# Giving the broadcast id rows for the lookups more places, and reordering transposes and PSUM evacuations around the tile boundaries

A Trainium2 kernel in raw Bass, reviewed for correctness before it was run.

## The reference

~~~python
import numpy as np
import jax
import jax.numpy as jnp
def _softmax(x, axis=-1):
    return jax.nn.softmax(x, axis=axis)
def _gelu(x):
    return jax.nn.gelu(x, approximate=True)
def _silu(x):
    return jax.nn.silu(x)
def _sigmoid(x):
    return jax.nn.sigmoid(x)
def _layernorm(x, axis=-1, eps=1e-05):
    m = jnp.mean(x, axis=axis, keepdims=True)
    v = jnp.var(x, axis=axis, keepdims=True)
    return (x - m) / jnp.sqrt(v + eps)
def _scatter_add(tgt, idx, src, axis=0):
    return tgt.at[idx].add(src)
def _segment_sum(src, seg, n):
    return jax.ops.segment_sum(src, seg, n)
kernel_name = 'mk_dlrm_tower_d1_rec_r8_9914cb'
def setup_inputs(seed: int=0):
    np.random.seed(seed)
    _w = jnp.asarray
    def _rec_inputs():
        import jax
        import jax.numpy as jnp
        _tk = jax.random.key(seed)
        ids = jnp.stack([jax.random.randint(jax.random.fold_in(_tk, 200 + f), (512,), 0, v, jnp.int32) for f, v in enumerate([1250, 12500, 1250, 1000, 1250, 1250, 125000, 12500, 1250, 1000, 1000, 1250, 1000, 12500, 12500, 12500, 12500, 1250, 12500, 12500, 1250, 1250, 1000, 1250, 1250, 1000])], axis=1)
        tbl_0 = 0.05 * jax.random.normal(jax.random.fold_in(_tk, 500 + 0), (1250, 128), jnp.float32)
        tbl_1 = 0.05 * jax.random.normal(jax.random.fold_in(_tk, 500 + 1), (12500, 128), jnp.float32)
        tbl_2 = 0.05 * jax.random.normal(jax.random.fold_in(_tk, 500 + 2), (1250, 128), jnp.float32)
        tbl_3 = 0.05 * jax.random.normal(jax.random.fold_in(_tk, 500 + 3), (1000, 128), jnp.float32)
        tbl_4 = 0.05 * jax.random.normal(jax.random.fold_in(_tk, 500 + 4), (1250, 128), jnp.float32)
        tbl_5 = 0.05 * jax.random.normal(jax.random.fold_in(_tk, 500 + 5), (1250, 128), jnp.float32)
        tbl_6 = 0.05 * jax.random.normal(jax.random.fold_in(_tk, 500 + 6), (125000, 128), jnp.float32)
        tbl_7 = 0.05 * jax.random.normal(jax.random.fold_in(_tk, 500 + 7), (12500, 128), jnp.float32)
        tbl_8 = 0.05 * jax.random.normal(jax.random.fold_in(_tk, 500 + 8), (1250, 128), jnp.float32)
        tbl_9 = 0.05 * jax.random.normal(jax.random.fold_in(_tk, 500 + 9), (1000, 128), jnp.float32)
        tbl_10 = 0.05 * jax.random.normal(jax.random.fold_in(_tk, 500 + 10), (1000, 128), jnp.float32)
        tbl_11 = 0.05 * jax.random.normal(jax.random.fold_in(_tk, 500 + 11), (1250, 128), jnp.float32)
        tbl_12 = 0.05 * jax.random.normal(jax.random.fold_in(_tk, 500 + 12), (1000, 128), jnp.float32)
        tbl_13 = 0.05 * jax.random.normal(jax.random.fold_in(_tk, 500 + 13), (12500, 128), jnp.float32)
        tbl_14 = 0.05 * jax.random.normal(jax.random.fold_in(_tk, 500 + 14), (12500, 128), jnp.float32)
        tbl_15 = 0.05 * jax.random.normal(jax.random.fold_in(_tk, 500 + 15), (12500, 128), jnp.float32)
        tbl_16 = 0.05 * jax.random.normal(jax.random.fold_in(_tk, 500 + 16), (12500, 128), jnp.float32)
        tbl_17 = 0.05 * jax.random.normal(jax.random.fold_in(_tk, 500 + 17), (1250, 128), jnp.float32)
        tbl_18 = 0.05 * jax.random.normal(jax.random.fold_in(_tk, 500 + 18), (12500, 128), jnp.float32)
        tbl_19 = 0.05 * jax.random.normal(jax.random.fold_in(_tk, 500 + 19), (12500, 128), jnp.float32)
        tbl_20 = 0.05 * jax.random.normal(jax.random.fold_in(_tk, 500 + 20), (1250, 128), jnp.float32)
        tbl_21 = 0.05 * jax.random.normal(jax.random.fold_in(_tk, 500 + 21), (1250, 128), jnp.float32)
        tbl_22 = 0.05 * jax.random.normal(jax.random.fold_in(_tk, 500 + 22), (1000, 128), jnp.float32)
        tbl_23 = 0.05 * jax.random.normal(jax.random.fold_in(_tk, 500 + 23), (1250, 128), jnp.float32)
        tbl_24 = 0.05 * jax.random.normal(jax.random.fold_in(_tk, 500 + 24), (1250, 128), jnp.float32)
        tbl_25 = 0.05 * jax.random.normal(jax.random.fold_in(_tk, 500 + 25), (1000, 128), jnp.float32)
        _rk = jax.random.fold_in(_tk, 7)
        r_dense_x = -0.000514642 + 1.00011 * jax.random.normal(jax.random.fold_in(_rk, 101), (512, 128), jnp.float32)
        W_top1 = 0.0456912 * jax.random.normal(jax.random.fold_in(_tk, 801), (479, 512), jnp.float32)
        W_top2 = 0.0441942 * jax.random.normal(jax.random.fold_in(_tk, 802), (512, 256), jnp.float32)
        W_top3 = 0.0625 * jax.random.normal(jax.random.fold_in(_tk, 803), (256, 1), jnp.float32)
        b_top1 = jnp.zeros((512,), jnp.float32)
        b_top2 = jnp.zeros((256,), jnp.float32)
        return (r_dense_x, ids, tbl_0, tbl_1, tbl_2, tbl_3, tbl_4, tbl_5, tbl_6, tbl_7, tbl_8, tbl_9, tbl_10, tbl_11, tbl_12, tbl_13, tbl_14, tbl_15, tbl_16, tbl_17, tbl_18, tbl_19, tbl_20, tbl_21, tbl_22, tbl_23, tbl_24, tbl_25, W_top1, b_top1, W_top2, b_top2, W_top3)
    r_dense_x, ids, tbl_0, tbl_1, tbl_2, tbl_3, tbl_4, tbl_5, tbl_6, tbl_7, tbl_8, tbl_9, tbl_10, tbl_11, tbl_12, tbl_13, tbl_14, tbl_15, tbl_16, tbl_17, tbl_18, tbl_19, tbl_20, tbl_21, tbl_22, tbl_23, tbl_24, tbl_25, W_top1, b_top1, W_top2, b_top2, W_top3 = _rec_inputs()
    def _L0_rec_setup():
        import jax, jax.numpy as jnp
        import numpy as np
        F = 26
        D = 128
        B = 2048
        _TRIU_I, _TRIU_J = np.triu_indices(F + 1, k=1)
        _TRIU_I = jnp.asarray(_TRIU_I)
        _TRIU_J = jnp.asarray(_TRIU_J)
        key = jax.random.key(seed)
        k1, k2 = jax.random.split(key)
        sparse_x = jax.random.normal(k1, (B, F, D), dtype=jnp.float32)
        dense_x = jax.random.normal(k2, (B, D), dtype=jnp.float32)
        return {'sparse_x': sparse_x, 'dense_x': dense_x}
    _L0_rec_all = _L0_rec_setup()
    _L0_rec_in = {k: v for k, v in _L0_rec_all.items() if k in ()}
    del _L0_rec_all
    return {'r_dense_x': r_dense_x, 'ids': ids, 'tbl_0': tbl_0, 'tbl_1': tbl_1, 'tbl_2': tbl_2, 'tbl_3': tbl_3, 'tbl_4': tbl_4, 'tbl_5': tbl_5, 'tbl_6': tbl_6, 'tbl_7': tbl_7, 'tbl_8': tbl_8, 'tbl_9': tbl_9, 'tbl_10': tbl_10, 'tbl_11': tbl_11, 'tbl_12': tbl_12, 'tbl_13': tbl_13, 'tbl_14': tbl_14, 'tbl_15': tbl_15, 'tbl_16': tbl_16, 'tbl_17': tbl_17, 'tbl_18': tbl_18, 'tbl_19': tbl_19, 'tbl_20': tbl_20, 'tbl_21': tbl_21, 'tbl_22': tbl_22, 'tbl_23': tbl_23, 'tbl_24': tbl_24, 'tbl_25': tbl_25, 'W_top1': W_top1, 'b_top1': b_top1, 'W_top2': W_top2, 'b_top2': b_top2, 'W_top3': W_top3}
def reference(r_dense_x, ids, tbl_0, tbl_1, tbl_2, tbl_3, tbl_4, tbl_5, tbl_6, tbl_7, tbl_8, tbl_9, tbl_10, tbl_11, tbl_12, tbl_13, tbl_14, tbl_15, tbl_16, tbl_17, tbl_18, tbl_19, tbl_20, tbl_21, tbl_22, tbl_23, tbl_24, tbl_25, W_top1, b_top1, W_top2, b_top2, W_top3):
    import jax
    import jax.numpy as jnp
    def _L0_rec_ref(sparse_x, dense_x):
        import jax, jax.numpy as jnp
        import numpy as np
        F = 26
        D = 128
        B = 2048
        _TRIU_I, _TRIU_J = np.triu_indices(F + 1, k=1)
        _TRIU_I = jnp.asarray(_TRIU_I)
        _TRIU_J = jnp.asarray(_TRIU_J)
        combined = jnp.concatenate([sparse_x, dense_x[:, None, :]], axis=1)
        interact = jnp.einsum('bfd,bgd->bfg', combined, combined)
        return interact[:, _TRIU_I, _TRIU_J]
    e = jnp.stack([tbl_0[ids[:, 0]], tbl_1[ids[:, 1]], tbl_2[ids[:, 2]], tbl_3[ids[:, 3]], tbl_4[ids[:, 4]], tbl_5[ids[:, 5]], tbl_6[ids[:, 6]], tbl_7[ids[:, 7]], tbl_8[ids[:, 8]], tbl_9[ids[:, 9]], tbl_10[ids[:, 10]], tbl_11[ids[:, 11]], tbl_12[ids[:, 12]], tbl_13[ids[:, 13]], tbl_14[ids[:, 14]], tbl_15[ids[:, 15]], tbl_16[ids[:, 16]], tbl_17[ids[:, 17]], tbl_18[ids[:, 18]], tbl_19[ids[:, 19]], tbl_20[ids[:, 20]], tbl_21[ids[:, 21]], tbl_22[ids[:, 22]], tbl_23[ids[:, 23]], tbl_24[ids[:, 24]], tbl_25[ids[:, 25]]], axis=1)
    z = _L0_rec_ref(e, r_dense_x)
    z = z.reshape(z.shape[0], -1)
    h = jnp.concatenate([z, r_dense_x], axis=1)
    h = jnp.maximum(h @ W_top1 + b_top1, 0.0)
    h = jnp.maximum(h @ W_top2 + b_top2, 0.0)
    y = h @ W_top3
    return y
_drawn_inputs = setup_inputs
def setup_inputs(seed=0):
    import zlib
    import numpy as np
    out = dict(_drawn_inputs(seed))
    spreads = {'b_top1': (0.0, 0.1), 'b_top2': (0.0, 0.1)}
    factors = {}
    for name, (base, spread) in spreads.items():
        noise = np.random.default_rng([zlib.crc32(name.encode()), seed]).standard_normal(out[name].shape)
        drawn = base * np.exp(spread * noise) if base else spread * noise
        out[name] = jnp.asarray(drawn.astype(out[name].dtype))
    for name, factor in factors.items():
        out[name] = (out[name] * factor).astype(out[name].dtype)
    return out
~~~

## The kernel before

This version passed the check below.

~~~python
from contextlib import ExitStack
import concourse.bass as bass
from concourse import mybir
F32 = mybir.dt.float32
F32R = mybir.dt.float32r
I32 = mybir.dt.int32
ALU = mybir.AluOpType
ACT = mybir.ActivationFunctionType
P = 128
TILES = 4
BATCH = TILES * P
FIELDS = 26
SLOTS = FIELDS + 1
D = 128
VOCAB = [1250, 12500, 1250, 1000, 1250, 1250, 125000, 12500, 1250, 1000, 1000, 1250, 1000,
         12500, 12500, 12500, 12500, 1250, 12500, 12500, 1250, 1250, 1000, 1250, 1250, 1000]
LOOK_FIELDS = [3, 9, 10, 12, 22, 25, 0, 2, 4, 5]
GATHER_FIELDS = [f for f in range(FIELDS) if f not in LOOK_FIELDS]
NL = len(LOOK_FIELDS)
NG = len(GATHER_FIELDS)
DENSE = NL
SLOT_FIELDS = LOOK_FIELDS + [FIELDS] + GATHER_FIELDS
CHUNKS = [-(-VOCAB[f] // P) for f in LOOK_FIELDS]
MAX_CHUNKS = max(CHUNKS)
CHUNK_KINDS = sorted(set(CHUNKS))
COUPLES = NL // 2
STEPS = [CHUNKS[2 * j] for j in range(COUPLES)]
STEP0 = [sum(STEPS[:j]) for j in range(COUPLES + 1)]
RING = 7
ACT_COUPLES = [1, 2, 3]
DVE_STEPS = [STEPS[j] - (j in ACT_COUPLES) for j in range(COUPLES)]
DVE_STEP0 = [sum(DVE_STEPS[:j]) for j in range(COUPLES + 1)]
ACT_STEP0 = [STEP0[j] - DVE_STEP0[j] for j in range(COUPLES + 1)]
WIDE_HELD = 2
FIRST_COPIED = 8
COPY_CHUNKS = 8
HEAD_STEPS = 4
LEAD_STEPS = 3
assert all(CHUNKS[2 * j] == CHUNKS[2 * j + 1] for j in range(COUPLES))
ARENA = 58
PLACE = [0, 8, 16, 24, 32, 40, 48, 0, 10, 20]
FREED_BY = [None] * 7 + [0, 1, 1]
for _i in range(7, NL):
    _last = max(f for f in range(7) if PLACE[f] < PLACE[_i] + CHUNKS[_i] and PLACE[_i] < PLACE[f] + CHUNKS[f])
    assert FREED_BY[_i] == _last // 2
GROUP = 4
NGROUPS = NG // GROUP
H1 = 512
H2 = 256
N1 = H1 // P
N2 = H2 // P
HALF = N1 // 2
JQ = P // 4
QB = JQ // 2
PACKS = [
    (16, 0, [(1, 0, 11), (0, 1, 16)]),
    (8, 0, [(1, 0, 8), (0, 1, 8)]),
    (4, 0, [(8, 8, 3), (1, 0, 4), (0, 1, 4)]),
    (24, 16, [(1, 0, 3), (0, 1, 8)]),
    (2, 0, [(4, 4, 6), (1, 0, 2), (0, 1, 2)]),
    (1, 0, [(2, 2, 13)]),
    (26, 24, [(0, 1, 2)]),
]
PACK_ENDS = [0, 2, 6]
DOTS = [(16, 11, 1), (4, 12, 3), (1, 3, len(PACKS))]
def pack_order():
    order = []
    for g0, f0, dims in PACKS:
        box = [(f0, g0)]
        for step_g, step_f, count in dims:
            box = [(f + n * step_f, g + n * step_g) for f, g in box for n in range(count)]
        order += box
    return order
PAIRS = SLOTS * (SLOTS - 1) // 2
assert sorted(pack_order()) == [(f, g) for f in range(SLOTS) for g in range(f + 1, SLOTS)]
PAIR_CHUNKS = -(-PAIRS // P)
def pack_count(dims):
    n = 1
    for _, _, count in dims:
        n *= count
    return n
for _c, _end in enumerate(PACK_ENDS):
    assert sum(pack_count(dims) for _, _, dims in PACKS[:_end + 1]) >= min(PAIRS, (_c + 1) * P)
def turn_index(t, g):
    return 1 + t * NGROUPS + g
def build(nc, ids_gather, ids_look, x, tables, looks, w1, b1, w2, b2, w3, out):
    with ExitStack() as ctx:
        def sb(name, shape, dt=F32):
            return ctx.enter_context(nc.sbuf_tensor(name, shape, dt))
        def sem(name):
            return ctx.enter_context(nc.semaphore(name))
        ident = sb("ident", [P, P])
        zeros = sb("zeros", [P, P])
        row_ids = sb("row_ids", [P, len(CHUNK_KINDS), MAX_CHUNKS])
        minus_ids = sb("minus_ids", [P, len(CHUNK_KINDS), MAX_CHUNKS])
        ids_rows = sb("ids_rows", [P, TILES * NG], I32)
        ids_wide = sb("ids_wide", [P, WIDE_HELD, 2 * BATCH], I32)
        with nc.sbuf_tensor("table", [P, ARENA, D], F32) as table:
            pass
        low = sb("low", [P, ARENA, D], F32R)
        high = sb("high", [P, ARENA, D], F32R)
        onehot = sb("onehot", [P, RING, 2 * BATCH], F32R)
        rows = sb("rows", [P, TILES * NG, D])
        x_rows = sb("x_rows", [P, TILES, D])
        dense = sb("dense", [P, BATCH])
        vecs = sb("vecs", [P, BATCH // 2, SLOTS, 2])
        dots = sb("dots", [P, SLOTS, 32])
        pairs = sb("pairs", [P, PAIR_CHUNKS * P])
        pairs_t = sb("pairs_t", [P, PAIR_CHUNKS, P])
        w1_sb = sb("w1_sb", [P, PAIR_CHUNKS + 1, H1])
        w2_sb = sb("w2_sb", [P, N1, H2])
        w3_sb = sb("w3_sb", [P, N2])
        b1_sb = sb("b1_sb", [P, N1])
        b2_sb = sb("b2_sb", [P, N2])
        h1 = sb("h1", [P, N1, P])
        h2 = sb("h2", [P, N2, P])
        y = x_rows[0:1, :, :].rearrange("p t d -> p (t d)")
        turn_ps = ctx.enter_context(nc.psum_tensor("turn_ps", [P, 2, 512], F32))
        gram_ps = ctx.enter_context(nc.psum_tensor("gram_ps", [P, 2, 512], F32))
        look_ps = ctx.enter_context(nc.psum_tensor("look_ps", [P, 4, 512], F32))
        ids_landed = sem("ids_landed")
        wide_landed = [sem(f"wide_landed{j}") for j in range(COUPLES)]
        head_landed = [sem(f"head_landed{i}") for i in range(2)]
        high_head = sem("high_head")
        low_head = sem("low_head")
        table_landed = [sem(f"table_landed{i}") for i in range(NL)]
        x_landed, w1_landed, w2_landed, small_landed = sem("x_landed"), sem("w1_landed"), sem("w2_landed"), sem("small_landed")
        rows_landed = [[sem(f"rows_landed{t}_{g}") for g in range(NGROUPS)] for t in range(TILES)]
        blank = sem("blank")
        consts_ready = sem("consts_ready")
        zeros_ready = sem("zeros_ready")
        high_ready = sem("high_ready")
        high_copied = sem("high_copied")
        low_ready = sem("low_ready")
        hot_ready = sem("hot_ready")
        hot_act = sem("hot_act")
        minus_ready = sem("minus_ready")
        apart_ready = sem("apart_ready")
        step_used = sem("step_used")
        look_saved = sem("look_saved")
        last_look_saved = sem("last_look_saved")
        turned = sem("turned")
        turn_saved = sem("turn_saved")
        gram_done = sem("gram_done")
        dots_ready = sem("dots_ready")
        pairs_packed = sem("pairs_packed")
        pairs_turned = sem("pairs_turned")
        pairs_saved = [sem("pairs_saved_act"), sem("pairs_saved_dve")]
        h1_done = sem("h1_done")
        h1_saved = [sem("h1_saved_dve"), sem("h1_saved_act")]
        h2_done = sem("h2_done")
        h2_saved = [sem("h2_saved_dve"), sem("h2_saved_act")]
        y_done = sem("y_done")
        y_saved = sem("y_saved")
        out_landed = sem("out_landed")
        def part(arena, i):
            return arena[:, PLACE[i]:PLACE[i] + CHUNKS[i], :]
        def copied(i):
            return (gram_ps, turn_ps)[i % 2][:].rearrange("p b (k d) -> p (b k) d", d=D)[:, 0:min(CHUNKS[i], COPY_CHUNKS), :]
        def head(arena, i):
            return part(arena, i)[:, 0:HEAD_STEPS, :]
        def rest(arena, i):
            return part(arena, i)[:, HEAD_STEPS:, :]
        def kind(j):
            return CHUNK_KINDS.index(STEPS[j])
        def h1_cols(n):
            return look_ps[:, 2 + n // HALF, (n % HALF) * P:(n % HALF + 1) * P]
        def turned_pairs(c):
            return look_ps[:, 1 - c % 2, (2 + c // 2) * P:(3 + c // 2) * P]
        def tile_vecs(t, slots):
            return vecs[:, t * P // 2:(t + 1) * P // 2, slots, :]
        block = ctx.enter_context(nc.Block())
        @block.sync
        def _(sp):
            def wide_dma(j):
                if j >= WIDE_HELD:
                    sp.wait_ge(hot_ready, DVE_STEP0[j - WIDE_HELD + 1])
                    if j - WIDE_HELD in ACT_COUPLES:
                        sp.wait_ge(hot_act, ACT_STEP0[j - WIDE_HELD + 1])
                sp.dma_start(ids_wide[:, j % WIDE_HELD, :],
                             ids_look[j * 2 * BATCH:(j + 1) * 2 * BATCH].rearrange("(o n) -> o n", o=1)
                             .to_broadcast([P, 2 * BATCH])).then_inc(wide_landed[j], 16)
            def table_dma(i):
                if FREED_BY[i] is not None:
                    sp.wait_ge(step_used, STEP0[FREED_BY[i] + 1])
                sp.dma_start(part(table, i), looks[i].rearrange("(p k) d -> p k d", p=P)
                             ).then_inc(table_landed[i], 16)
            sp.dma_start(ids_rows[:], ids_gather).then_inc(ids_landed, 16)
            wide_dma(0)
            for i in range(2):
                sp.dma_start(head(table, i), looks[i].rearrange("(p k) d -> p k d", p=P)[:, 0:HEAD_STEPS, :]
                             ).then_inc(head_landed[i], 16)
            for i in range(2):
                sp.dma_start(rest(table, i), looks[i].rearrange("(p k) d -> p k d", p=P)[:, HEAD_STEPS:, :]
                             ).then_inc(table_landed[i], 16)
            wide_dma(1)
            table_dma(2)
            table_dma(3)
            sp.dma_start(x_rows[:], x.rearrange("(t p) d -> p t d", p=P)).then_inc(x_landed, 16)
            table_dma(4)
            table_dma(5)
            table_dma(6)
            wide_dma(2)
            table_dma(7)
            wide_dma(3)
            table_dma(8)
            table_dma(9)
            wide_dma(4)
            sp.dma_start(w1_sb[:].rearrange("p c n -> p (c n)"), w1).then_inc(w1_landed, 16)
            sp.dma_start(b1_sb[:], b1).then_inc(small_landed, 16)
            sp.dma_start(b2_sb[:], b2).then_inc(small_landed, 16)
            sp.dma_start(w3_sb[:], w3).then_inc(small_landed, 16)
            sp.dma_start(w2_sb[:], w2.rearrange("(n p) m -> p n m", p=P)).then_inc(w2_landed, 16)
            sp.wait_ge(y_saved, TILES)
            sp.dma_start(out.rearrange("b o -> o b"), y).then_inc(out_landed, 16)
            sp.wait_ge(out_landed, 16)
        @block.gpsimd
        def _(pool):
            for n, chunks in enumerate(CHUNK_KINDS):
                nc.gpsimd.iota(row_ids[:, n, 0:chunks], pattern=[[1, chunks]], base=0, channel_multiplier=chunks,
                               allow_small_or_imprecise_dtypes=True).then_inc(consts_ready, 1)
            nc.gpsimd.memset(ident[:], 0.0).then_inc(blank, 1)
            pool.wait_ge(blank, 1)
            nc.gpsimd.affine_select(out=ident[:], in_=ident[:], compare_op=ALU.not_equal, fill=1.0, base=0,
                                    pattern=[[-1, P]], channel_multiplier=1).then_inc(consts_ready, 1)
            pool.wait_ge(ids_landed, 16)
            for t in range(TILES):
                for i in range(NG):
                    nc.gpsimd.indirect_dma_start(
                        rows[:, t * NG + i, :], None, tables[GATHER_FIELDS[i]],
                        bass.IndirectOffsetOnAxis(ap=ids_rows[:, t * NG + i:t * NG + i + 1], axis=0)
                    ).then_inc(rows_landed[t][i // GROUP], 16)
        @block.tensor
        def _(pe):
            part_of_code = ExitStack()
            def go_on(name):
                part_of_code.close()
                part_of_code.enter_context(nc.body(name, valid_engines=[mybir.EngineType.PE]))
            def hop(name):
                pe.br(f"{name}_pad")
                go_on(f"{name}_back")
            def pad(name):
                pe.br(f"{name}_over")
                go_on(f"{name}_pad")
                pe.wait_ge(zeros_ready, 1)
                pe.br(f"{name}_back")
                go_on(f"{name}_over")
            def look_up(j):
                if j >= 2:
                    pe.wait_ge(look_saved, j - 1)
                head = HEAD_STEPS if j == 0 else LEAD_STEPS
                order = [(f, name, k) for name in ("high", "low") for f in range(2) for k in range(head)]
                if j > 0:
                    order[:2 * head] = [(f, "high", k) for k in range(head) for f in range(2)]
                order += [(f, name, k) for k in range(head, STEPS[j]) for f in range(2) for name in ("high", "low")]
                for f, name, k in order:
                    i = 2 * j + f
                    if f == 0 and name == "high":
                        if k < DVE_STEPS[j]:
                            pe.wait_ge(hot_ready, DVE_STEP0[j] + k + 1)
                        else:
                            pe.wait_ge(hot_act, ACT_STEP0[j + 1])
                    if j == 0 and k == 0:
                        pe.wait_ge(high_head if name == "high" else low_head, i + 1)
                    if k == (HEAD_STEPS if j == 0 else 0):
                        pe.wait_ge(high_ready if name == "high" else low_ready, i + 1)
                    weights = part(high if name == "high" else low, i)[:, k, :]
                    mm = nc.tensor.matmul(look_ps[:, j % 2 * 2 + f, :], weights,
                                          onehot[:, (STEP0[j] + k) % RING, f * BATCH:(f + 1) * BATCH],
                                          start=(name == "high" and k == 0),
                                          stop=(name == "low" and k == STEPS[j] - 1))
                    if f == 1 and name == "low":
                        mm.then_inc(step_used, 1)
                    if j == COUPLES - 1 and f == 1 and name == "low" and k % 2 == 1 and k < 2 * NGROUPS:
                        turn(0, k // 2)
                    if j == COUPLES - 1 and f == 1 and name == "low" and k == STEPS[j] - 2:
                        hop("tile0")
            def turn_x():
                pe.wait_ge(x_landed, 16)
                for i in range(TILES):
                    mm = nc.tensor.transpose(turn_ps[:, 0, i * P:(i + 1) * P], x_rows[:, i, :], ident[:])
                mm.then_inc(turned, 1)
            def turn(t, g):
                n = turn_index(t, g)
                pe.wait_ge(turn_saved, n - 1)
                pe.wait_ge(rows_landed[t][g], 16 * GROUP)
                for i in range(GROUP):
                    mm = nc.tensor.transpose(turn_ps[:, n % 2, i * P:(i + 1) * P],
                                             rows[:, t * NG + g * GROUP + i, :], ident[:])
                mm.then_inc(turned, 1)
            def gram(t, b, pad_at=None):
                if b == 0:
                    pe.wait_ge(turn_saved, turn_index(t, NGROUPS - 1) + 1)
                    if t > 0:
                        pe.wait_ge(dots_ready, t * len(DOTS))
                for q in range(QB):
                    if q == pad_at:
                        pad(f"gram{t}_{b}")
                    for j in range(4):
                        s = t * P + j * JQ + b * QB + q
                        v = vecs[:, s // 2, :, s % 2]
                        mm = nc.tensor.matmul(gram_ps[32 * j:32 * j + SLOTS, b, q * SLOTS:(q + 1) * SLOTS],
                                              v, v, start=True, stop=True)
                if b == 1:
                    mm.then_inc(gram_done, 1)
            def layer1_dense(t, n0=0, n1=N1):
                if t > 0:
                    pe.wait_ge(h1_saved[0], t * HALF)
                    pe.wait_ge(h1_saved[1], t * HALF)
                for n in range(n0, n1):
                    nc.tensor.matmul(h1_cols(n), w1_sb[:, PAIR_CHUNKS, n * P:(n + 1) * P],
                                     dense[:, t * P:(t + 1) * P], start=(n % HALF == 0), stop=False,
                                     skip_group_check=True)
            def turn_pairs(t, c):
                pe.wait_ge(pairs_packed, t * PAIR_CHUNKS + c + 1)
                if c == 1 and t > 0:
                    pe.wait_ge(y_saved, t)
                if c == 2:
                    pe.wait_ge(pairs_saved[0], t * 2 + 1)
                nc.tensor.transpose(turned_pairs(c), pairs[:, c * P:(c + 1) * P], ident[:]).then_inc(pairs_turned, 1)
            def layer1_pairs(t, c, n0=0, n1=N1):
                if c < 2:
                    pe.wait_ge(pairs_saved[0], t * 2 + c + 1)
                else:
                    pe.wait_ge(pairs_saved[1], t + 1)
                for n in range(n0, n1):
                    mm = nc.tensor.matmul(h1_cols(n), w1_sb[:, c, n * P:(n + 1) * P],
                                          pairs_t[:, c, :], start=False, stop=(c == PAIR_CHUNKS - 1),
                                          skip_group_check=True)
                    if c == PAIR_CHUNKS - 1 and n % HALF == HALF - 1:
                        mm.then_inc(h1_done, 1)
            def layer2(t, m):
                for n in range(N1):
                    if m == 0:
                        pe.wait_ge(h1_saved[n // HALF], t * HALF + n % HALF + 1)
                    mm = nc.tensor.matmul(look_ps[:, m, 0:P], w2_sb[:, n, m * P:(m + 1) * P],
                                          h1[:, n, :], start=(n == 0), stop=(n == N1 - 1))
                mm.then_inc(h2_done, 1)
            def layer2_both(t):
                for n in range(N1):
                    pe.wait_ge(h1_saved[n // HALF], t * HALF + n % HALF + 1)
                    for m in range(N2):
                        mm = nc.tensor.matmul(look_ps[:, m, 0:P], w2_sb[:, n, m * P:(m + 1) * P],
                                              h1[:, n, :], start=(n == 0), stop=(n == N1 - 1))
                        if n == N1 - 1:
                            mm.then_inc(h2_done, 1)
            def layer3(t):
                if t > 0:
                    pe.wait_ge(y_saved, t)
                for m in range(N2):
                    pe.wait_ge(h2_saved[m], t + 1)
                    mm = nc.tensor.matmul(look_ps[0:1, 0, P:2 * P], w3_sb[:, m:m + 1], h2[:, m, :],
                                          start=(m == 0), stop=(m == N2 - 1))
                mm.then_inc(y_done, 1)
            def keep_clock(count):
                for _ in range(count):
                    nc.tensor.matmul(look_ps[:, 2, 0:4 * SLOTS], zeros[:], zeros[:, 0:4 * SLOTS],
                                     start=True, stop=True)
            pe.wait_ge(zeros_ready, 1)
            keep_clock(12)
            pe.wait_ge(wide_landed[0], 16)
            keep_clock(3)
            pe.wait_ge(head_landed[0], 16)
            keep_clock(2)
            look_up(0)
            pe.wait_ge(consts_ready, len(CHUNK_KINDS) + 1)
            turn_x()
            for j in range(1, COUPLES):
                look_up(j)
            turn(1, 0)
            pe.wait_ge(look_saved, COUPLES)
            pe.wait_ge(last_look_saved, 1)
            gram(0, 0)
            pad("tile0")
            turn(1, 1)
            hop("pairs0")
            gram(0, 1)
            pe.wait_ge(w1_landed, 16)
            layer1_dense(0)
            pad("pairs0")
            turn(1, 2)
            turn(1, 3)
            turn_pairs(0, 0)
            turn_pairs(0, 1)
            layer1_pairs(0, 0)
            turn_pairs(0, 2)
            layer1_pairs(0, 1)
            layer1_pairs(0, 2)
            gram(1, 0)
            pe.wait_ge(w2_landed, 16)
            layer2(0, 0)
            layer2(0, 1)
            gram(1, 1)
            turn(2, 0)
            layer1_dense(1)
            layer3(0)
            hop("gram2_0")
            turn_pairs(1, 0)
            turn_pairs(1, 1)
            turn(2, 1)
            layer1_pairs(1, 0)
            turn_pairs(1, 2)
            turn(2, 2)
            layer1_pairs(1, 1)
            layer1_pairs(1, 2)
            turn(2, 3)
            pad("gram2_0")
            layer2(1, 0)
            hop("gram2_1")
            gram(2, 0)
            pad("gram2_1")
            layer2(1, 1)
            gram(2, 1)
            layer1_dense(2)
            layer3(1)
            turn(3, 0)
            turn_pairs(2, 0)
            turn_pairs(2, 1)
            layer1_pairs(2, 0)
            turn_pairs(2, 2)
            layer1_pairs(2, 1)
            hop("gram3_0")
            layer1_pairs(2, 2)
            turn(3, 1)
            layer2(2, 0)
            layer2(2, 1)
            turn(3, 2)
            layer3(2)
            hop("gram3_1")
            turn(3, 3)
            gram(3, 0, pad_at=QB // 2)
            gram(3, 1, pad_at=QB // 2)
            layer1_dense(3, 0, N1 - 1)
            turn_pairs(3, 0)
            layer1_dense(3, N1 - 1, N1)
            layer1_pairs(3, 0, 0, HALF)
            turn_pairs(3, 1)
            layer1_pairs(3, 0, HALF, N1)
            turn_pairs(3, 2)
            layer1_pairs(3, 1)
            layer1_pairs(3, 2)
            layer2_both(3)
            layer3(3)
            pe.br("tensor_end")
            part_of_code.close()
            nc.switch_bb("tensor_end")
        @block.vector
        def _(dve):
            copy = nc.vector.tensor_copy
            def subtract(out, a, b):
                return nc.vector.tensor_tensor(out, a, b, ALU.subtract)
            def make_low(i):
                if i < FIRST_COPIED:
                    dve.wait_ge(high_ready, i + 1)
                    subtract(part(low, i), part(table, i), part(high, i).bitcast(F32)).then_inc(low_ready, 1)
                    return
                dve.wait_ge(high_copied, i - FIRST_COPIED + 1)
                n = min(CHUNKS[i], COPY_CHUNKS)
                ins = subtract(part(low, i)[:, 0:n, :], part(table, i)[:, 0:n, :], copied(i))
                if n < CHUNKS[i]:
                    ins = subtract(part(low, i)[:, n:, :], part(table, i)[:, n:, :], part(high, i)[:, n:, :].bitcast(F32))
                ins.then_inc(low_ready, 1)
            def make_hot(j, k):
                if k == 0:
                    dve.wait_ge(wide_landed[j], 16)
                q = STEP0[j] + k
                if q >= RING:
                    dve.wait_ge(step_used, q - RING + 1)
                nc.vector.tensor_scalar(onehot[:, q % RING, :], ids_wide[:, j % WIDE_HELD, :],
                                        row_ids[:, kind(j), k:k + 1], None, ALU.is_equal).then_inc(hot_ready, 1)
            def pack(t):
                dve.wait_ge(gram_done, t + 1)
                done = at = 0
                for piece, (first, count, until) in enumerate(DOTS):
                    products = gram_ps[:, :, 0:QB * SLOTS].rearrange("p h (q g) -> p g h q", g=SLOTS)
                    nc.vector.transpose(dots[:, first:first + count, :], products[:, first:first + count]
                                        ).then_inc(dots_ready, 1)
                    dve.wait_ge(dots_ready, t * len(DOTS) + piece + 1)
                    for m in range(done, until):
                        g, f, dims = PACKS[m]
                        n = pack_count(dims)
                        src = bass.AP(tensor=dots[:].tensor, offset=g * 32 + f,
                                      ap=[[SLOTS * 32, P]] + [[32 * step_g + step_f, count]
                                                              for step_g, step_f, count in dims])
                        names = "abc"[:len(dims)]
                        dst = pairs[:, at:at + n]
                        if len(dims) > 1:
                            dst = dst.rearrange(f"p ({' '.join(names)}) -> p {' '.join(names)}",
                                                **{a: d[2] for a, d in zip(names, dims)})
                        ins = copy(dst, src)
                        if m in PACK_ENDS:
                            ins.then_inc(pairs_packed, 1)
                        at += n
                    done = until
            def save_pairs(t):
                dve.wait_ge(pairs_turned, (t + 1) * PAIR_CHUNKS)
                copy(pairs_t[:, 2, :], turned_pairs(2)).then_inc(pairs_saved[1], 1)
            def save_h1(t):
                dve.wait_ge(h1_done, t * 2 + 1)
                for n in range(HALF):
                    nc.vector.tensor_scalar(h1[:, n, :], h1_cols(n), b1_sb[:, n:n + 1],
                                            0.0, ALU.add, ALU.max).then_inc(h1_saved[0], 1)
            def save_h2(t):
                dve.wait_ge(h2_done, t * 2 + 1)
                nc.vector.tensor_scalar(h2[:, 0, :], look_ps[:, 0, 0:P], b2_sb[:, 0:1], 0.0, ALU.add,
                                        ALU.max).then_inc(h2_saved[0], 1)
            nc.vector.memset(zeros[:], 0.0).then_inc(zeros_ready, 1)
            nc.vector.memset(pairs[:, PAIRS:], 0.0)
            dve.wait_ge(consts_ready, len(CHUNK_KINDS))
            for n, chunks in enumerate(CHUNK_KINDS):
                nc.vector.tensor_scalar(minus_ids[:, n, 0:chunks], row_ids[:, n, 0:chunks], -1.0, None, ALU.mult
                                        ).then_inc(minus_ready, 1)
            for k in range(HEAD_STEPS):
                make_hot(0, k)
            for i in range(2):
                dve.wait_ge(high_head, i + 1)
                subtract(head(low, i), head(table, i), head(high, i).bitcast(F32)).then_inc(low_head, 1)
            make_hot(0, HEAD_STEPS)
            for i in range(2):
                dve.wait_ge(high_ready, i + 1)
                subtract(rest(low, i), rest(table, i), rest(high, i).bitcast(F32)).then_inc(low_ready, 1)
            for k in range(HEAD_STEPS + 1, STEPS[0]):
                make_hot(0, k)
            for j in range(1, COUPLES):
                make_hot(j, 0)
                make_hot(j, 1)
                make_low(2 * j)
                make_hot(j, 2)
                make_low(2 * j + 1)
                for k in range(LEAD_STEPS, DVE_STEPS[j]):
                    make_hot(j, k)
            dve.wait_ge(step_used, STEP0[COUPLES])
            copy(vecs[:, :, NL - 1, :], look_ps[:, (COUPLES - 1) % 2 * 2 + 1, :].rearrange("p (b o) -> p b o", o=2)
                 ).then_inc(last_look_saved, 1)
            dve.wait_ge(small_landed, 48)
            for t in range(TILES):
                pack(t)
                save_pairs(t)
                save_h1(t)
                save_h2(t)
        @block.scalar
        def _(act):
            copy = nc.scalar.copy
            def make_high(i):
                act.wait_ge(table_landed[i], 16)
                copy(part(high, i), part(table, i)).then_inc(high_ready, 1)
            def copy_high(i):
                act.wait_ge(high_ready, i + 1)
                if i - 2 >= FIRST_COPIED:
                    act.wait_ge(low_ready, i - 1)
                if i % 2 == 1:
                    act.wait_ge(turn_saved, 1)
                    act.wait_ge(hot_act, ACT_STEP0[COUPLES])
                n = min(CHUNKS[i], COPY_CHUNKS)
                copy(copied(i), part(high, i)[:, 0:n, :].bitcast(F32)).then_inc(high_copied, 1)
            def make_hot(j):
                k = DVE_STEPS[j]
                q = STEP0[j] + k
                m = ACT_STEP0[j]
                apart = turn_ps[:].rearrange("p b n -> p (b n)")
                if m == 0:
                    act.wait_ge(minus_ready, len(CHUNK_KINDS))
                    act.wait_ge(turn_saved, 1)
                else:
                    act.wait_ge(hot_act, m)
                act.wait_ge(wide_landed[j], 16)
                nc.scalar.activation(apart, ids_wide[:, j % WIDE_HELD, :], ACT.Abs,
                                     bias=minus_ids[:, kind(j), k:k + 1]).then_inc(apart_ready, 1)
                act.wait_ge(apart_ready, m + 1)
                act.wait_ge(step_used, q - RING + 1)
                nc.scalar.activation(onehot[:, q % RING, :], apart, ACT.Relu, bias=1.0, scale=-1.0
                                     ).then_inc(hot_act, 1)
            def save_look(j):
                act.wait_ge(step_used, STEP0[j + 1])
                b = j % 2 * 2
                if j < COUPLES - 1:
                    copy(vecs[:, :, 2 * j:2 * j + 2, :], look_ps[:, b:b + 2, :].rearrange("p f (b o) -> p b f o", o=2)
                         ).then_inc(look_saved, 1)
                else:
                    copy(vecs[:, :, 2 * j, :], look_ps[:, b, :].rearrange("p (b o) -> p b o", o=2)).then_inc(look_saved, 1)
            def save_x():
                act.wait_ge(turned, 1)
                copy(dense[:], turn_ps[:, 0, :])
                copy(vecs[:, :, DENSE, :], turn_ps[:, 0, :].rearrange("p (b o) -> p b o", o=2)).then_inc(turn_saved, 1)
            def save_turn(t, g):
                n = turn_index(t, g)
                s = NL + 1 + g * GROUP
                act.wait_ge(turned, n + 1)
                copy(tile_vecs(t, slice(s, s + GROUP)),
                     turn_ps[:, n % 2, :].rearrange("p (s b o) -> p b s o", s=GROUP, o=2)).then_inc(turn_saved, 1)
            def save_pairs(t):
                for c in range(2):
                    act.wait_ge(pairs_turned, t * PAIR_CHUNKS + c + 1)
                    copy(pairs_t[:, c, :], turned_pairs(c)).then_inc(pairs_saved[0], 1)
            def save_h1(t):
                act.wait_ge(h1_done, t * 2 + 2)
                for n in range(HALF, N1):
                    nc.scalar.activation(h1[:, n, :], h1_cols(n), ACT.Relu,
                                         bias=b1_sb[:, n:n + 1]).then_inc(h1_saved[1], 1)
            def save_h2(t):
                act.wait_ge(h2_done, t * 2 + 2)
                nc.scalar.activation(h2[:, 1, :], look_ps[:, 1, 0:P], ACT.Relu,
                                     bias=b2_sb[:, 1:2]).then_inc(h2_saved[1], 1)
            def save_y(t):
                act.wait_ge(y_done, t + 1)
                copy(y[:, t * P:(t + 1) * P], look_ps[0:1, 0, P:2 * P]).then_inc(y_saved, 1)
            act.wait_ge(zeros_ready, 1)
            nc.scalar.activation(h1[0:1, 0, :], zeros[0:1, :], ACT.Relu)
            for i in range(2):
                act.wait_ge(head_landed[i], 16)
                copy(head(high, i), head(table, i)).then_inc(high_head, 1)
            for i in range(2):
                act.wait_ge(table_landed[i], 16)
                copy(rest(high, i), rest(table, i)).then_inc(high_ready, 1)
            make_high(2)
            make_high(3)
            save_look(0)
            save_x()
            make_high(4)
            make_hot(1)
            make_high(5)
            save_look(1)
            make_high(6)
            make_hot(2)
            make_high(7)
            save_look(2)
            make_high(8)
            copy_high(8)
            make_hot(3)
            make_high(9)
            copy_high(9)
            save_look(3)
            save_turn(0, 0)
            save_turn(0, 1)
            save_turn(0, 2)
            save_turn(0, 3)
            save_look(4)
            save_turn(1, 0)
            act.wait_ge(small_landed, 48)
            save_turn(1, 1)
            save_turn(1, 2)
            save_turn(1, 3)
            save_pairs(0)
            save_h1(0)
            save_h2(0)
            save_turn(2, 0)
            save_y(0)
            save_pairs(1)
            save_turn(2, 1)
            save_turn(2, 2)
            save_h1(1)
            save_turn(2, 3)
            save_h2(1)
            save_y(1)
            save_turn(3, 0)
            save_pairs(2)
            save_h1(2)
            save_turn(3, 1)
            save_h2(2)
            save_turn(3, 2)
            save_y(2)
            save_turn(3, 3)
            save_pairs(3)
            save_h1(3)
            save_h2(3)
            save_y(3)
def kernel(**inputs):
    import numpy as np
    import concourse.bacc as bacc
    from concourse.bass_utils import run_bass_kernel_spmd
    row_of = {}
    for i in range(SLOTS):
        for j in range(i + 1, SLOTS):
            row_of[i, j] = len(row_of)
    order = [row_of[tuple(sorted((SLOT_FIELDS[f], SLOT_FIELDS[g])))] for f, g in pack_order()]
    w1_in = np.asarray(inputs["W_top1"])
    w1 = np.zeros(((PAIR_CHUNKS + 1) * P, H1), w1_in.dtype)
    w1[:PAIRS] = w1_in[np.array(order)]
    w1[PAIR_CHUNKS * P:] = w1_in[PAIRS:]
    ids = np.asarray(inputs["ids"])
    arrays = {
        "ids_gather": ids[:, GATHER_FIELDS].reshape(TILES, P, NG).transpose(1, 0, 2).reshape(P, -1),
        "ids_look": ids[:, LOOK_FIELDS].T.reshape(-1),
        "x": inputs["r_dense_x"],
        "w1": w1.reshape(PAIR_CHUNKS + 1, P, H1).transpose(1, 0, 2).reshape(P, -1),
        "b1": np.asarray(inputs["b_top1"]).reshape(N1, P).T,
        "w2": inputs["W_top2"],
        "b2": np.asarray(inputs["b_top2"]).reshape(N2, P).T,
        "w3": np.asarray(inputs["W_top3"]).reshape(N2, P).T,
    }
    for i, f in enumerate(LOOK_FIELDS):
        rows = np.asarray(inputs[f"tbl_{f}"])
        padded = np.zeros((CHUNKS[i] * P, D), rows.dtype)
        padded[:VOCAB[f]] = rows
        arrays[f"tbl_{f}"] = padded
    for f in GATHER_FIELDS:
        arrays[f"tbl_{f}"] = inputs[f"tbl_{f}"]
    nc = bacc.Bacc("TRN2", target_bir_lowering=False, num_devices=1)
    given, dram = {}, {}
    for name, a in arrays.items():
        given[f"{name}_dram"] = np.ascontiguousarray(a)
        dram[name] = nc.dram_tensor(f"{name}_dram", given[f"{name}_dram"].shape,
                                    mybir.dt.from_np(given[f"{name}_dram"].dtype), kind="ExternalInput").ap()
    out = nc.dram_tensor("out_dram", (BATCH, 1), F32, kind="ExternalOutput").ap()
    build(nc, dram["ids_gather"], dram["ids_look"], dram["x"], {f: dram[f"tbl_{f}"] for f in GATHER_FIELDS},
          [dram[f"tbl_{f}"] for f in LOOK_FIELDS], dram["w1"], dram["b1"], dram["w2"], dram["b2"], dram["w3"], out)
    result = run_bass_kernel_spmd(nc, [given], core_ids=[0])
    return result.results[0]["out_dram"]
~~~

## The change

The broadcast id rows of the one-hot lookups should land earlier, so couples 2 and 3 get their own buffers inside the part of `rows` that only the last tile's gathers fill later. Only couple 4 then reuses a slot of `ids_wide`, and the last tile's gathers wait until the one-hot steps have read the borrowed space. TensorE also issues some transposes earlier: a second turn of tile 1 before the first gram, and the first pair chunk of tiles 0 and 2. ScalarE's evacuations are split per chunk so they follow the same order.

~~~diff
--- before.py
+++ after.py
@@ -30,9 +30,10 @@
 ACT_COUPLES = [1, 2, 3]
 DVE_STEPS = [STEPS[j] - (j in ACT_COUPLES) for j in range(COUPLES)]
 DVE_STEP0 = [sum(DVE_STEPS[:j]) for j in range(COUPLES + 1)]
 ACT_STEP0 = [STEP0[j] - DVE_STEP0[j] for j in range(COUPLES + 1)]
-WIDE_HELD = 2
+WIDE_PLACE = [0, 1, 2, 3, 0]
+WIDE_OWN = 2
 FIRST_COPIED = 8
 COPY_CHUNKS = 8
 HEAD_STEPS = 4
 LEAD_STEPS = 3
@@ -93,9 +94,9 @@
         zeros = sb("zeros", [P, P])
         row_ids = sb("row_ids", [P, len(CHUNK_KINDS), MAX_CHUNKS])
         minus_ids = sb("minus_ids", [P, len(CHUNK_KINDS), MAX_CHUNKS])
         ids_rows = sb("ids_rows", [P, TILES * NG], I32)
-        ids_wide = sb("ids_wide", [P, WIDE_HELD, 2 * BATCH], I32)
+        ids_wide = sb("ids_wide", [P, WIDE_OWN, 2 * BATCH], I32)
         with nc.sbuf_tensor("table", [P, ARENA, D], F32) as table:
             pass
         low = sb("low", [P, ARENA, D], F32R)
         high = sb("high", [P, ARENA, D], F32R)
@@ -160,8 +161,14 @@
         def head(arena, i):
             return part(arena, i)[:, 0:HEAD_STEPS, :]
         def rest(arena, i):
             return part(arena, i)[:, HEAD_STEPS:, :]
+        def wide(j):
+            place = WIDE_PLACE[j]
+            if place < WIDE_OWN:
+                return ids_wide[:, place, :]
+            first = (TILES - 1) * NG + (place - WIDE_OWN) * (2 * BATCH // D)
+            return rows[:, first:first + 2 * BATCH // D, :].rearrange("p n d -> p (n d)").bitcast(I32)
         def kind(j):
             return CHUNK_KINDS.index(STEPS[j])
         def h1_cols(n):
             return look_ps[:, 2 + n // HALF, (n % HALF) * P:(n % HALF + 1) * P]
@@ -172,13 +179,11 @@
         block = ctx.enter_context(nc.Block())
         @block.sync
         def _(sp):
             def wide_dma(j):
-                if j >= WIDE_HELD:
-                    sp.wait_ge(hot_ready, DVE_STEP0[j - WIDE_HELD + 1])
-                    if j - WIDE_HELD in ACT_COUPLES:
-                        sp.wait_ge(hot_act, ACT_STEP0[j - WIDE_HELD + 1])
-                sp.dma_start(ids_wide[:, j % WIDE_HELD, :],
+                if j == COUPLES - 1:
+                    sp.wait_ge(hot_ready, DVE_STEP0[1])
+                sp.dma_start(wide(j),
                              ids_look[j * 2 * BATCH:(j + 1) * 2 * BATCH].rearrange("(o n) -> o n", o=1)
                              .to_broadcast([P, 2 * BATCH])).then_inc(wide_landed[j], 16)
             def table_dma(i):
                 if FREED_BY[i] is not None:
@@ -197,13 +202,13 @@
             table_dma(2)
             table_dma(3)
             sp.dma_start(x_rows[:], x.rearrange("(t p) d -> p t d", p=P)).then_inc(x_landed, 16)
             table_dma(4)
+            wide_dma(2)
             table_dma(5)
             table_dma(6)
-            wide_dma(2)
+            wide_dma(3)
             table_dma(7)
-            wide_dma(3)
             table_dma(8)
             table_dma(9)
             wide_dma(4)
             sp.dma_start(w1_sb[:].rearrange("p c n -> p (c n)"), w1).then_inc(w1_landed, 16)
@@ -224,8 +229,11 @@
             nc.gpsimd.affine_select(out=ident[:], in_=ident[:], compare_op=ALU.not_equal, fill=1.0, base=0,
                                     pattern=[[-1, P]], channel_multiplier=1).then_inc(consts_ready, 1)
             pool.wait_ge(ids_landed, 16)
             for t in range(TILES):
+                if t == TILES - 1:
+                    pool.wait_ge(hot_ready, DVE_STEP0[4])
+                    pool.wait_ge(hot_act, ACT_STEP0[4])
                 for i in range(NG):
                     nc.gpsimd.indirect_dma_start(
                         rows[:, t * NG + i, :], None, tables[GATHER_FIELDS[i]],
                         bass.IndirectOffsetOnAxis(ap=ids_rows[:, t * NG + i:t * NG + i + 1], axis=0)
@@ -312,8 +320,10 @@
                                      dense[:, t * P:(t + 1) * P], start=(n % HALF == 0), stop=False,
                                      skip_group_check=True)
             def turn_pairs(t, c):
                 pe.wait_ge(pairs_packed, t * PAIR_CHUNKS + c + 1)
+                if c == 0 and t > 0:
+                    pe.wait_ge(h2_saved[1], t)
                 if c == 1 and t > 0:
                     pe.wait_ge(y_saved, t)
                 if c == 2:
                     pe.wait_ge(pairs_saved[0], t * 2 + 1)
@@ -367,21 +377,21 @@
             turn_x()
             for j in range(1, COUPLES):
                 look_up(j)
             turn(1, 0)
+            turn(1, 1)
             pe.wait_ge(look_saved, COUPLES)
             pe.wait_ge(last_look_saved, 1)
             gram(0, 0)
             pad("tile0")
-            turn(1, 1)
+            turn(1, 2)
             hop("pairs0")
             gram(0, 1)
             pe.wait_ge(w1_landed, 16)
             layer1_dense(0)
             pad("pairs0")
-            turn(1, 2)
+            turn_pairs(0, 0)
             turn(1, 3)
-            turn_pairs(0, 0)
             turn_pairs(0, 1)
             layer1_pairs(0, 0)
             turn_pairs(0, 2)
             layer1_pairs(0, 1)
@@ -411,11 +421,11 @@
             pad("gram2_1")
             layer2(1, 1)
             gram(2, 1)
             layer1_dense(2)
+            turn_pairs(2, 0)
             layer3(1)
             turn(3, 0)
-            turn_pairs(2, 0)
             turn_pairs(2, 1)
             layer1_pairs(2, 0)
             turn_pairs(2, 2)
             layer1_pairs(2, 1)
@@ -428,9 +438,10 @@
             layer3(2)
             hop("gram3_1")
             turn(3, 3)
             gram(3, 0, pad_at=QB // 2)
-            gram(3, 1, pad_at=QB // 2)
+            gram(3, 1)
+            pad("gram3_1")
             layer1_dense(3, 0, N1 - 1)
             turn_pairs(3, 0)
             layer1_dense(3, N1 - 1, N1)
             layer1_pairs(3, 0, 0, HALF)
@@ -465,9 +476,9 @@
                     dve.wait_ge(wide_landed[j], 16)
                 q = STEP0[j] + k
                 if q >= RING:
                     dve.wait_ge(step_used, q - RING + 1)
-                nc.vector.tensor_scalar(onehot[:, q % RING, :], ids_wide[:, j % WIDE_HELD, :],
+                nc.vector.tensor_scalar(onehot[:, q % RING, :], wide(j),
                                         row_ids[:, kind(j), k:k + 1], None, ALU.is_equal).then_inc(hot_ready, 1)
             def pack(t):
                 dve.wait_ge(gram_done, t + 1)
                 done = at = 0
@@ -563,9 +574,9 @@
                     act.wait_ge(turn_saved, 1)
                 else:
                     act.wait_ge(hot_act, m)
                 act.wait_ge(wide_landed[j], 16)
-                nc.scalar.activation(apart, ids_wide[:, j % WIDE_HELD, :], ACT.Abs,
+                nc.scalar.activation(apart, wide(j), ACT.Abs,
                                      bias=minus_ids[:, kind(j), k:k + 1]).then_inc(apart_ready, 1)
                 act.wait_ge(apart_ready, m + 1)
                 act.wait_ge(step_used, q - RING + 1)
                 nc.scalar.activation(onehot[:, q % RING, :], apart, ACT.Relu, bias=1.0, scale=-1.0
@@ -587,12 +598,11 @@
                 s = NL + 1 + g * GROUP
                 act.wait_ge(turned, n + 1)
                 copy(tile_vecs(t, slice(s, s + GROUP)),
                      turn_ps[:, n % 2, :].rearrange("p (s b o) -> p b s o", s=GROUP, o=2)).then_inc(turn_saved, 1)
-            def save_pairs(t):
-                for c in range(2):
-                    act.wait_ge(pairs_turned, t * PAIR_CHUNKS + c + 1)
-                    copy(pairs_t[:, c, :], turned_pairs(c)).then_inc(pairs_saved[0], 1)
+            def save_pairs(t, c):
+                act.wait_ge(pairs_turned, t * PAIR_CHUNKS + c + 1)
+                copy(pairs_t[:, c, :], turned_pairs(c)).then_inc(pairs_saved[0], 1)
             def save_h1(t):
                 act.wait_ge(h1_done, t * 2 + 2)
                 for n in range(HALF, N1):
                     nc.scalar.activation(h1[:, n, :], h1_cols(n), ACT.Relu,
@@ -638,30 +648,34 @@
             save_turn(1, 0)
             act.wait_ge(small_landed, 48)
             save_turn(1, 1)
             save_turn(1, 2)
+            save_pairs(0, 0)
             save_turn(1, 3)
-            save_pairs(0)
+            save_pairs(0, 1)
             save_h1(0)
             save_h2(0)
             save_turn(2, 0)
             save_y(0)
-            save_pairs(1)
+            save_pairs(1, 0)
+            save_pairs(1, 1)
             save_turn(2, 1)
             save_turn(2, 2)
             save_h1(1)
             save_turn(2, 3)
             save_h2(1)
+            save_pairs(2, 0)
             save_y(1)
             save_turn(3, 0)
-            save_pairs(2)
+            save_pairs(2, 1)
             save_h1(2)
             save_turn(3, 1)
             save_h2(2)
             save_turn(3, 2)
             save_y(2)
             save_turn(3, 3)
-            save_pairs(3)
+            save_pairs(3, 0)
+            save_pairs(3, 1)
             save_h1(3)
             save_h2(3)
             save_y(3)
 def kernel(**inputs):
~~~

## The check

The check is the build for the chip, then a run in the instruction-level simulator with its race detector on. The run must end, and the outputs must be finite and agree with the reference within bounds. The ways it can end:

A. it passes
B. a data race: two accesses to the same memory (SBUF, PSUM or DRAM) that nothing orders, a PSUM bank conflict among them
C. a semaphore race: a wait that different increments can meet, or an increment or clear that is not ordered with a wait and can change what the wait sees
D. deadlock or hang: instructions wait on each other for ever, whether the build finds the cycle, the simulator stops, or the run times out
E. NaN or inf turns up in an output or on the way
F. wrong values: finite, but they differ from the reference by more than the check allows
G. a read of memory that was never written or still holds another tile's data, or an access out of bounds
H. the build refuses the kernel: no space, an operand or instruction that the hardware rules do not allow, or a check of the builder such as low-precision accumulation
I. the chip stops the program with an error

## The review, before the run

Constants first. `STEPS` = [8,8,8,10,10], `DVE_STEP0` = [0,8,15,22,31,41], `ACT_STEP0` = [0,0,1,2,3,3], `NG` = 16.

**Borrowed space in `rows`.** `wide(2)` is `rows[:, 48:56, :]` and `wide(3)` is `rows[:, 56:64, :]`. They are disjoint, end exactly at `TILES * NG` = 64, and lie wholly in tile 3's part. Each is 1024 words viewed as I32, so the DMA needs no cast and the compare and `ACT.Abs` see the same integers as before. Gathers of tiles 0 to 2 write only 0:48.

Tile 3's gathers come after `pool.wait_ge(hot_ready, DVE_STEP0[4])`, which is 31, and `pool.wait_ge(hot_act, ACT_STEP0[4])`, which is 3. VectorE's step 31 is the last of couple 3. The third `hot_act` comes from the Relu that waited for the Abs reading `wide(3)`. Both readers of both places are therefore finished. The readers waited for `wide_landed`, so the write-after-write with the broadcast DMA is ordered too.

**`ids_wide`.** Couple 4 reuses place 0. Couple 0 is read only by VectorE (0 is not in `ACT_COUPLES`), in 8 steps, and `sp.wait_ge(hot_ready, DVE_STEP0[1])` waits for 8. Place 1 is never reused.

**Deadlock through the queues.** `wide_dma(2)` and `wide_dma(3)` no longer wait. `table_dma(7)` to `table_dma(9)` need `step_used` 8 and 16, which depend only on earlier loads. The Pool wait delays only tile 3, whose first consumer is `turn(3, 0)`, long after the lookups.

**`turn_ps`.** Turn n uses bank n % 2 and waits for `turn_saved` n-1, which covers turn n-2.
- `turn(1, 1)` is n=6 and needs 5. ScalarE reaches 5 at `save_turn(0, 3)`, before `save_look(4)`, so there is no cycle with the later `look_saved` wait.
- `turn(1, 2)` needs 6, from `save_turn(1, 0)`.
- `turn(1, 3)` needs 7, from `save_turn(1, 1)`, which ScalarE runs before `save_pairs(0, 0)`.

**`look_ps` banks 0 and 1; the place of least trust is `turn_pairs(2, 0)` before `layer3(1)`.** Chunk 0 goes to bank 1, which ScalarE reads in `save_h2(1)`. The old order relied on `layer3(1)` to wait for that. The new `pe.wait_ge(h2_saved[1], t)` asks for 2, exactly the increment of `save_h2(1)`. VectorE's read of chunk 2 of tile 1 in bank 1 is closed by the `pairs_saved[1]` wait in `layer1_pairs(1, 2)`.

While `save_pairs(2, 0)` reads bank 1, TensorE writes bank 0 (`layer3(1)`) or `turn_ps`. `turn_pairs(2, 2)` returns to bank 1 only after `pairs_saved[0]` reaches 5. `turn_pairs(2, 1)` still waits for `y_saved` 2 in bank 0. No accumulation group is open in a bank when a transpose starts there; the open layer-1 groups sit in banks 2 and 3.

**ScalarE order against TensorE order.**
- Tile 0: turn 1.2, pairs 0.0, turn 1.3, pairs 0.1, the same on both engines.
- Tile 2: `save_h2(1)`, `save_pairs(2, 0)`, `save_y(1)`, `save_turn(3, 0)`, `save_pairs(2, 1)` match layer2(1,1), pairs 2.0, layer3(1), turn 3.0, pairs 2.1. `pack(2)` needs only `gram_done` 3, after VectorE's `save_h2(1)`.
- `pairs_saved[0]` still gains two per tile, in chunk order.

**`pairs` and `pairs_t`.** VectorE repacks only after `pairs_turned` reaches 3(t+1). `save_pairs(2, 0)` follows a transpose that is later in TensorE order than every layer-1 read of tile 1.

**Branches.** `gram3_1` still has one hop and one pad; `pad("gram3_1")` replaces the `pad_at` form, so names stay unique. `tile0` and `pairs0` keep hop before pad.

**Space and numerics.** `ids_wide` keeps its size, so the `table`/`low` overlay is unchanged. Accumulation order in every sum is unchanged. The small remaining doubt is an I32 view of `rows` as a DMA destination.

A 92%, B 3%, C 1%, D 1%, E 0.5%, F 1%, G 0.5%, H 1%, I 0%.

Forecast: A

## The result

The version passed the check.

## An earlier try

An earlier version of this change failed with a data race:

~~~text
PsumBankConflict: PSUM bank conflict (core 0): PE WRITE(look_ps) and the earlier Activation READ(look_ps) both use PSUM bank 5, partitions 0-31, and nothing orders them: the earlier instruction is Activation instruction #51 and engine PE is only synchronized with Activation instructions through #50. Two engines may not access one 2048-byte PSUM bank within the same 32-partition quadrant at the same time, reads included and whether or not their bytes overlap (here partitions 0-127 on Activation and 0-127 on PE): the bank is one single-ported RAM per partition and the hardware does not arbitrate. On trn2 the NEFF runs to completion and NRT reports TRAINIUM_NC_ERROR_TYPE_PSUM_COLLISION (NRT_EXEC_COMPLETED_WITH_ERR, code 1004), a colliding read can return corrupted data and a colliding Activation or DVE write is mostly dropped; measured for every pairing of a PE write, an Activation read or write and a DVE read or write in one block, clean across quadrants and across banks. Order the two with a semaphore wait, or put them on different banks. (neuron-cc's scheduler fences such pairs, in a pass concourse does not run; Tile serializes the accesses to each PSUM bank.)
[cut]
~~~

From that version to this one:

~~~diff
--- before.py
+++ after.py
@@ -321,6 +321,8 @@
                                      skip_group_check=True)
             def turn_pairs(t, c):
                 pe.wait_ge(pairs_packed, t * PAIR_CHUNKS + c + 1)
+                if c == 0 and t > 0:
+                    pe.wait_ge(h2_saved[1], t)
                 if c == 1 and t > 0:
                     pe.wait_ge(y_saved, t)
                 if c == 2:
@@ -422,9 +424,9 @@
             layer1_dense(2)
             turn_pairs(2, 0)
             layer3(1)
+            turn(3, 0)
             turn_pairs(2, 1)
             layer1_pairs(2, 0)
-            turn(3, 0)
             turn_pairs(2, 2)
             layer1_pairs(2, 1)
             hop("gram3_0")
@@ -663,8 +665,8 @@
             save_h2(1)
             save_pairs(2, 0)
             save_y(1)
+            save_turn(3, 0)
             save_pairs(2, 1)
-            save_turn(3, 0)
             save_h1(2)
             save_turn(3, 1)
             save_h2(2)
~~~

## Which parts matter

Each of these was run through the same check:

- the change without its part at lines 316 to 375 (from `if c == 1 and t > 0:`) of the kernel before: deadlocked ("DeadlockException: Deadlock detected! / simulate(): machine quiescent with 61 timeline(s) still parked — deadlock: /   core 0 I-1516: parked on SemWait { wait: SyncWait { sync_type: semaphore, id: 161, ant_name: Some("h1_done"), wait_mode: sem_ge_imm, wait_value: Some(1), wait_reg: None }, receive_overhead_ns: 7 }")

## Why

**The early pair transpose of tile 2.** `turn_pairs(2, 0)` now stands before `layer3(1)` and writes bank 1 of `look_ps`. ScalarE's `save_h2(1)` reads that bank. In the kernel before, `layer3(1)` came first, and its waits on `h2_saved` covered the read. The moved transpose needs its own order: `pe.wait_ge(h2_saved[1], t)` asks for 2 at t = 2, the value `save_h2(1)` produces.

The earlier try moved the transpose without that wait, and the detector reported PSUM bank 5. `turn_ps` and `gram_ps` take two banks each, so bank 5 is `look_ps[:, 1, :]`.

The instruction numbers agree. Counting ScalarE's compute instructions from the first `activation` as 1, `save_turn(2, 3)` is #50 and `save_h2(1)` is #51. TensorE was synchronized through #50 by the `turn_saved` wait in `gram(2, 0)`, so only the read at #51 was uncovered.

The new wait cannot block for ever. `layer2(1, 1)`, which feeds `save_h2(1)`, stands earlier on TensorE, and so does `turn(2, 3)`, which ScalarE serves just before.

That step also put `turn(3, 0)` and `save_turn(3, 0)` back before the chunk-1 work, on both engines. The bank-5 read does not depend on this. Whether the move mattered otherwise is not run.

**Turns and pair chunks around the first tile boundary.** Both engines take their waits in program order, so a ScalarE save that waits for later TensorE work can hold back a save that TensorE itself is waiting for. TensorE issues `turn(1, 2)`, `turn_pairs(0, 0)`, `turn(1, 3)`, `turn_pairs(0, 1)`, and ScalarE saves in that order.

The run with one part left out removed the `h2_saved` wait, the added `turn(1, 1)` and the replacement by `turn(1, 2)`. The later edit that turns the old `turn(1, 2)` into `turn_pairs(0, 0)` stayed, so TensorE never issues `turn(1, 2)`.

- `turned` is 7 after `turn(1, 1)`. `turn(1, 3)` raises it to 8, which lets `save_turn(1, 2)` through on the wrong turn.
- ScalarE then stops at `save_turn(1, 3)`, which needs 9. The next increment is `turn(2, 0)`, later on TensorE.
- TensorE stops before that, at `layer1_pairs(0, 1)`, which needs `pairs_saved[0]` at 2. The holder is `save_pairs(0, 1)`, which stands after `save_turn(1, 3)` on ScalarE.
- VectorE's `save_h1(0)` therefore waits for `h1_done` at 1, the wait the message prints.

The full version issues every turn once, so the counts meet.

**Borrowed rows.** `wide(2)` and `wide(3)` are `rows[:, 48:56, :]` and `rows[:, 56:64, :]`, inside tile 3's part. Tile 3's gathers wait for `hot_ready` 31 and `hot_act` 3. These are the ends of couple 3's VectorE and ScalarE steps, and the readers had waited for `wide_landed`. A value one lower would leave a last reader uncovered; this is not run.

**Reused id slot.** Only couple 4 reuses place 0. Couple 0's readers are eight VectorE steps, and SP waits for `DVE_STEP0[1]`, which is 8. That wait is not the sole order: `table_dma(7)`, earlier on SP, waits for `step_used` 8, and TensorE reaches that count after its own wait for `hot_ready` 8.

**What stays open.** The `h2_saved` wait was not removed alone from the final version, and the Pool and SP waits were not removed at all. The need for the `h2_saved` and Pool waits follows from the code; the order that the SP wait gives is also given by the `step_used` waits before it on SP. No run shows whether the new order is faster.

## On a chip

The simulator pass does not show whether the new order saves time on a chip; nothing shown measures it. The Trainium skill's page on PSUM says the hardware does not arbitrate collisions in a bank and quadrant, and that reads near the edge of an overlap can go wrong without an error being raised, so on a chip the `h2_saved` wait is what keeps `turn_pairs(2, 0)` from writing bank 1 while `save_h2(1)` reads it.

## The review in hindsight

The review was right, and its place of least trust was where the earlier try had failed. The deciding step was: "The old order relied on `layer3(1)` to wait for that." It named the order lost by moving `turn_pairs(2, 0)`, then matched `pe.wait_ge(h2_saved[1], t)` at value 2 to the increment of `save_h2(1)`.

Its comparison of save order with issue order for tile 0 also bears on the deadlock in the run with a part left out, where one missing turn shifted the counts until the engines waited for each other. No real flaw shows in the argument.

## What to carry to other kernels

When an instruction moves ahead of another on the same engine, list the waits it used to inherit and check that each still stands before it; here a transpose moved ahead of `layer3` lost the wait for a read of its PSUM bank. Compare by physical bank, since disjoint columns do not make two engines safe. When transposes and their evacuations are reordered on two in-order engines, write both sequences side by side and count every increment, because one missing step can let a wait pass on the wrong event and then deadlock later.
